# A change to a kernel

A Trainium2 kernel in Tile. Each change is traced through the code before it is run; then its result is given, and at the end why.

## The inputs

From the reference program:

~~~python
kernel_name = 'mk_decoder_postln_d1_seqx_r4_1c490b'
~~~

The reference program's inputs, by name, type and shape:

~~~text
x: float32 [16, 256, 512]
fside_S2_0: float32 [256]
ctx_2048: float32 [16, 256, 512]
L0_attn_w_norm: float32 [512]
L0_attn_W_in: float32 [2576, 512]
L0_attn_w_conv: float32 [1024, 1, 4]
L0_attn_dt_bias: float32 [16]
L0_attn_A_log: float32 [16]
L0_attn_W_h2i: float32 [1024, 16]
L0_attn_W_out: float32 [512, 1024]
L0_xattn_k: float32 [32, 512]
L0_ffn_W: float32 [512, 512]
L0_ffn_b: float32 [512]
L0_ffn_lora_A: float32 [8, 16, 512]
L0_ffn_lora_B: float32 [8, 512, 16]
L0_ffn_gate_w: float32 [8, 512]
L0_ffn_gate_b: float32 [8]
~~~

## The kernel

This version passes the check below. Parts that the changes do not touch are left out, as marked.

~~~python
from contextlib import ExitStack
import concourse.bass as bass
import concourse.tile as tile
from concourse import mybir
from concourse.masks import make_identity
from concourse._compat import with_exitstack
F32 = mybir.dt.float32
AF = mybir.ActivationFunctionType
ALU = mybir.AluOpType
AX = mybir.AxisListType
PSUM = bass.MemoryType.PSUM
P = 128
B, S, D = 16, 256, 512
KD = D // P
NTOK = B * S
DI = 1024
NI = DI // P
H1, NST = 16, 16
HT = H1 * NST // P
HH = P // NST
RMS_EPS = 1.1920929e-07
LN_EPS = 1e-05
GT = 512
TT = GT // P
GB = GT // S
NH = 8
HX = S // NH
NL = D // P
NE, R = 8, 16
ER = NE * R
def layer_norm_stats(nc, pool, nhalf, src, tag):
    st = pool.tile([P, 6], F32, tag=f"st_{tag}", name=f"st_{tag}")
    nc.vector.bn_stats(st, src)
    mv = pool.tile([P, 2], F32, tag=f"mv_{tag}", name=f"mv_{tag}")
    nc.vector.bn_aggr(mv, st)
    ve = pool.tile([P, 1], F32, tag=f"ve_{tag}", name=f"ve_{tag}")
    nc.vector.tensor_scalar_add(ve, mv[:, 1:2], LN_EPS)
    rs = pool.tile([P, 1], F32, tag=f"rs_{tag}", name=f"rs_{tag}")
    nc.gpsimd.tensor_tensor(rs, ve, nhalf[:, 0:1], ALU.pow)
    return mv, rs
# ... lines 41 to 65 left out
):
    nc = tc.nc
    const = ctx.enter_context(tc.tile_pool(name="const", bufs=1))
    ident = const.tile([P, P], F32, name="ident")
    make_identity(nc, ident)
    nhalf = const.tile([P, TT], F32, name="nhalf")
    nc.gpsimd.memset(nhalf, -0.5)
    ctx.enter_context(tc.manual_schedule())
    dram = ctx.enter_context(tc.tile_pool(name="dram", bufs=1, space=bass.MemoryType.DRAM))
    SH = S // P
    first = [dram.tile([B, P, D], F32, name=f"first{i}") for i in range(SH)]
    wp = ctx.enter_context(tc.tile_pool(name="w", bufs=1))
    big = ctx.enter_context(tc.tile_pool(name="big", bufs=2))
    q2 = ctx.enter_context(tc.tile_pool(name="q2", bufs=2))
    q3 = ctx.enter_context(tc.tile_pool(name="q3", bufs=3))
    ps_t = ctx.enter_context(tc.tile_pool(name="ps_t", bufs=2, space=PSUM))
    ps_s = ctx.enter_context(tc.tile_pool(name="ps_s", bufs=2, space=PSUM))
    def load_T(h):
        T = q2.tile([P, D], F32, tag="T", name="T")
        nc.sync.dma_start(T, toep[h])
        return T
    def load_c(h):
        cT = q3.tile([P, NL, P], F32, tag="cT", name="cT")
        nc.sync.dma_start(cT, ctxT[h].rearrange("(c p) t -> p c t", p=P))
        return cT
    def load_v(h):
        vn = q3.tile([P, D], F32, tag="vn", name="vn", bufs=1)
        sh, hs = divmod(h, P // NH)
        nc.sync.dma_start(vn, first[sh][:, hs * NH : (hs + 1) * NH, :])
        return vn
    def turned_v(vn):
        tr = ps_t.tile([P, NL, P], F32, tag="tr", name="tr")
        for lc in range(NL):
            nc.tensor.transpose(tr[:, lc, :], vn[:, lc * P : (lc + 1) * P], ident)
        vT = q2.tile([P, NL, P], F32, tag="vT", name="vT")
        nc.scalar.copy(vT, tr)
        return vT
    def new_kv():
        return big.tile([P, NL, B, NH, NH], F32, tag="big", name="kv")
    def products(vT, cT, kv, mb):
        nc.vector.tensor_tensor(
            kv[:, mb],
            vT[:, mb].rearrange("p (b i) -> p b i", i=NH).unsqueeze(2)
            .to_broadcast([P, B, NH, NH]),
            cT[:, mb].rearrange("p (b j) -> p b j", j=NH).unsqueeze(3)
            .to_broadcast([P, B, NH, NH]),
            ALU.mult,
        )
    with ExitStack() as s1:
        w1 = s1.enter_context(tc.tile_pool(name="w1", bufs=1))
        xp = s1.enter_context(tc.tile_pool(name="x1", bufs=2 * TT))
        p1 = s1.enter_context(tc.tile_pool(name="p1", bufs=1))
        p2 = s1.enter_context(tc.tile_pool(name="p2", bufs=2))
        gp = s1.enter_context(tc.tile_pool(name="gp", bufs=NI))
        ps_mm = s1.enter_context(tc.tile_pool(name="ps_mm", bufs=4, space=PSUM))
        xg = x.rearrange("b (c p) d -> (b c) p d", p=P)
        xTg = xT.rearrange("(k p) n -> p k n", p=P)
        NG = NTOK // GT
        def load_x(g):
            xs = []
            for t in range(TT):
                xt = xp.tile([P, D], F32, tag="xt", name="xt")
                nc.sync.dma_start(xt, xg[g * TT + t])
                xs.append(xt)
            return xs
        xnT = p1.tile([P, KD, GT], F32, name="xnT")
# ... lines 132 to 137 left out
        XT = p1.tile([P, 4, 2, S], F32, name="XT")
        for i in range(4):
            Xs[f"T{i + 1}"] = XT[:, i]
        def load_xT(g, queue):
            queue.dma_start(xnT, xTg[:, :, g * GT : (g + 1) * GT])
        A11, A12, A22, S3, S1, S2, S4 = range(7)
        def token_sums(eng):
            eng.tensor_tensor(Xs["T1"], Xs["12"], Xs["11"], ALU.subtract)
            eng.tensor_tensor(Xs["T2"], Xs["22"], Xs["T1"], ALU.subtract)
            eng.tensor_tensor(Xs["T3"], Xs["22"], Xs["12"], ALU.subtract)
            eng.tensor_tensor(Xs["T4"], Xs["21"], Xs["T2"], ALU.subtract)
        def weight_sums(eng, w, p):
            eng.tensor_tensor(w[:, p, S1], w[:, p, S3], w[:, p, A22], ALU.add)
            eng.tensor_tensor(w[:, p, S2], w[:, p, S1], w[:, p, A11], ALU.subtract)
            eng.tensor_tensor(w[:, p, S3], w[:, p, A11], w[:, p, S3], ALU.subtract)
            eng.tensor_tensor(w[:, p, S4], w[:, p, A12], w[:, p, S2], ALU.subtract)
        xs_next = load_x(0)
        wn = wp.tile([P, KD], F32, name="wn")
        nc.scalar.dma_start(wn, w_norm.rearrange("(k p) -> p k", p=P))
        load_xT(0, nc.scalar)
        w_xi = big.tile([P, NI // 2, 7, 2, P], F32, tag="big", name="w_xi")
        for p in range(NI // 2):
            nc.sync.dma_start(w_xi[:, p, 0:4], Wxi[:, p])
        wc = w1.tile([P, NI, 4], F32, name="wc")
        nc.scalar.dma_start(wc, w_conv.rearrange("(c p) o k -> p c (o k)", p=P))
        w_dt = w1.tile([P, KD, 2 * H1], F32, name="w_dt")
        nc.scalar.dma_start(w_dt, WdtT.rearrange("(k p) t -> p k t", p=P))
        dtb = w1.tile([P, H1], F32, name="dtb")
        nc.sync.dma_start(dtb, dt_bias.partition_broadcast(P))
        expA = w1.tile([P, H1], F32, name="expA")
        nc.sync.dma_start(expA, A_log.partition_broadcast(P))
        w_z = big.tile([P, NI // 2, 7, 2, P], F32, tag="big", name="w_z")
        for p in range(NI // 2):
            nc.sync.dma_start(w_z[:, p, 0:4], Wz[:, p])
        w_bc = w1.tile([P, 2, 7, 2, P], F32, name="w_bc")
        nc.sync.dma_start(w_bc[:, :, 0:4], Wbc)
        w_h = w1.tile([P, 2, P], F32, name="w_h")
# ... lines 175 to 180 left out
        w_o = w1.tile([P, NI, D], F32, name="w_o")
        nc.sync.dma_start(w_o, WoutT.rearrange("(c p) d -> p c d", p=P))
        xis = [p1.tile([P, GB, S + 3], F32, name=f"xi{i}") for i in range(4)]
        for t in xis:
            nc.gpsimd.memset(t[:, :, 0:3], 0.0)
        mean = w1.tile([P, 2, NST], F32, name="mean")
# ... lines 187 to 189 left out
        sel = w1.tile([P, HT, 4, 2 * H1], F32, name="sel")
        nc.gpsimd.memset(sel, 0.0)
        def bank():
            return ps_mm.tile([P, 512], F32, tag="mm", name="mm")
        def product(ps, w, p, a, b, start=False, stop=False, upon=False):
            for kc in range(2):
                nc.tensor.matmul(
                    ps,
                    w[:, p, a, kc, :],
                    Xs[b][:, kc, :],
                    start=start and kc == 0,
                    stop=stop and kc == 1,
                    skip_group_check=upon,
                )
        def first_products(w, p, third):
            al, be = [
                ps_s.tile([P, 512], F32, tag="s", name="s") if third else bank() for _ in range(2)
            ]
            product(al[:, 0:S], w, p, A11, "11", start=True)
            product(al[:, S:], w, p, S2, "T2", stop=True)
            product(be[:, 0:S], w, p, S1, "T1", start=True)
            product(be[:, S:], w, p, S3, "T3", stop=True)
            return al, be
        def first_sums(al, be, to):
            u = p2.tile([P, S], F32, tag="u", name="u", bufs=3)
            nc.scalar.copy(u, al[:, 0:S])
            nc.vector.tensor_tensor(u, u, al[:, S:], ALU.add)
            nc.vector.tensor_tensor(to[3], u, be[:, S:], ALU.add)
            nc.vector.tensor_tensor(to[3], to[3], be[:, 0:S], ALU.add)
            return u
        def last_products(al, be, w, p):
            product(al[:, 0:S], w, p, A12, "21", upon=True)
            product(be[:, 0:S], w, p, S4, "22", upon=True)
            product(be[:, S:], w, p, A22, "T4", upon=True)
        def last_sums(al, be, u, to, func):
            nc.scalar.activation(to[0], al[:, 0:S], func)
            nc.vector.tensor_tensor(to[1], u, be[:, 0:S], ALU.add)
            nc.vector.tensor_tensor(to[2], u, be[:, S:], ALU.add)
        def rms(xs):
            ss = p2.tile([P, TT], F32, tag="ss", name="ss")
            for t in range(TT):
                sq = p2.tile([P, D], F32, tag="acc", name="sq", bufs=6)
                nc.scalar.activation(sq, xs[t], AF.Square, accum_out=ss[:, t : t + 1])
            ms = p2.tile([P, TT], F32, tag="ms", name="ms")
            nc.vector.tensor_scalar(ms, ss, 1.0 / D, RMS_EPS, ALU.mult, ALU.add)
            rstd = p2.tile([P, TT], F32, tag="rstd", name="rstd")
            nc.gpsimd.tensor_tensor(rstd, ms, nhalf, ALU.pow)
            return rstd
        def along_tokens(rstd):
            ps = ps_t.tile([P, GT], F32, tag="tr", name="rt")
            for t in range(TT):
                nc.tensor.matmul(
                    ps[:, t * P : (t + 1) * P],
                    rstd[:, t : t + 1].to_broadcast([P, P]),
                    ident,
                    start=True,
                    stop=True,
                )
            return ps
        def normed(rt):
            for kc in range(KD):
                nc.vector.scalar_tensor_tensor(
                    xnT[:, kc, :], xnT[:, kc, :], wn[:, kc : kc + 1], rt, ALU.mult, ALU.mult
                )
        bcs = [P, TT, H1]
        def dt_heads():
            d32 = ps_t.tile([P, P], F32, tag="tr", name="d32")
            for kc in range(KD):
                for q in range(TT):
                    nc.tensor.matmul(
                        d32[32 * q : 32 * (q + 1), :],
                        w_dt[:, kc, :],
                        xnT[:, kc, q * P : (q + 1) * P],
                        start=(kc == 0),
                        stop=(kc == KD - 1),
                    )
            dsb = p1.tile([P, P], F32, tag="dsb", name="dsb")
            nc.scalar.copy(dsb, d32)
            return dsb
        def widened(src, ht):
            wide = p2.tile([P, TT, HH, NST], F32, tag="wide", name="wide")
            nc.gpsimd.tensor_copy(
                wide,
                src[:, :, ht * HH : (ht + 1) * HH]
                .unsqueeze(3)
                .to_broadcast([P, TT, HH, NST]),
            )
            return wide
        def small(name):
            return p1.tile(bcs, F32, tag=name, name=name)
        def decays(dsb):
            dtok = ps_t.tile([P, TT, 2 * H1], F32, tag="tr", name="dtok")
            nc.tensor.transpose(dtok.rearrange("p t h -> p (t h)"), dsb, ident)
            dt, ab, e = small("dt"), small("ab"), small("e")
            nc.vector.tensor_tensor(
                dt, dtok[:, :, 0:H1], dtb.unsqueeze(1).to_broadcast(bcs), ALU.add
            )
            nc.vector.tensor_scalar(ab, dt, -1.0, None, ALU.mult)
            nc.vector.tensor_tensor(ab, ab, dt, ALU.max)
            nc.scalar.activation(e, ab, AF.Exp, scale=-1.0)
            yield
            u1, lg = small("u1"), small("lg")
            nc.vector.tensor_scalar_add(u1, e, 1.0)
            nc.scalar.activation(lg, u1, AF.Ln)
            yield
            same = small("same")
            nc.vector.tensor_scalar(same, u1, 1.0, None, ALU.is_equal)
            nc.vector.tensor_tensor(lg, lg, same, ALU.add)
            nc.vector.tensor_scalar_add(u1, u1, -1.0)
            nc.vector.tensor_tensor(u1, u1, same, ALU.add)
            nc.vector.reciprocal(u1, u1)
            nc.vector.tensor_tensor(lg, lg, u1, ALU.mult)
            nc.vector.tensor_tensor(lg, lg, e, ALU.mult)
            nc.vector.tensor_scalar(dt, dt, 0.0, None, ALU.max)
            nc.vector.tensor_tensor(dt, dt, lg, ALU.add)
            dA = small("dA")
            nc.vector.tensor_tensor(dA, dt, expA.unsqueeze(1).to_broadcast(bcs), ALU.mult)
            nc.scalar.activation(dA, dA, AF.Exp, scale=-1.0)
            dts[:] = [dt, dA]
            wides[:] = [widened(dt, 0), widened(dA, 0)]
            yield
        dts, wides = [], []
        def spread(wide):
            ps = ps_t.tile([P, GT], F32, tag="tr", name="bc")
            for t in range(TT):
                nc.tensor.transpose(
                    ps[:, t * P : (t + 1) * P],
                    wide[:, t].rearrange("p h n -> p (h n)"),
                    ident,
                )
            return ps
# ... lines 321 to 338 left out
        heads = {}
        for g in range(NG):
# ... lines 341 to 344 left out
            else:
                Ts, cTs = [load_T(0), load_T(1)], [load_c(0), load_c(1)]
            accs, zs, silus = [], [], []
            def places(kind, p):
                if kind == "x":
                    two = [t[:, :, 3:] for t in (xis[2 * p % 4], xis[2 * p % 4 + 1])]
                    return [t[:, b, :] for t in two for b in range(GB)]
                if kind == "z":
                    two = [gp.tile([P, GT], F32, tag="zs", name="zs") for _ in range(2)]
                    zs.extend(two)
                else:
                    two = [p2.tile([P, GT], F32, tag=kind, name=kind) for _ in range(2)]
                    (Bs if kind == "b" else Cs).extend(two)
                return [t[:, b * S : (b + 1) * S] for t in two for b in range(GB)]
            Bs, Cs = [], []
            def mixed(c):
                xi = xis[c % 4]
                acc = p2.tile([P, GB, S], F32, tag="acc", name="acc", bufs=6)
                nc.vector.tensor_scalar(acc, xi[:, :, 3:], wc[:, c, 3:4], None, ALU.mult)
                for k in range(2, -1, -1):
                    nc.vector.scalar_tensor_tensor(
                        acc, xi[:, :, k : k + S], wc[:, c, k : k + 1], acc, ALU.mult, ALU.add
                    )
                accs.append(acc)
                silus.append(acc)
            def head_means(ht):
                xm = ps_t.tile([P, GT], F32, tag="tr", name="xm")
# ... lines 372 to 379 left out
                m = p2.tile([P, GT], F32, tag="acc", name="m", bufs=6)
                nc.scalar.copy(m, xm)
                return m
            def states(ht, m, dtS, dAS):
                nc.vector.tensor_tensor(m, m, dtS, ALU.mult)
                nc.vector.tensor_tensor(Bs[ht], Bs[ht], m, ALU.mult)
                for b in range(GB):
                    one = Bs[ht][:, b * S : (b + 1) * S]
                    nc.vector.tensor_tensor_scan(
                        one, dAS[:, b * S : (b + 1) * S], one, 0.0, ALU.mult, ALU.add
                    )
            def outputs(ht):
                nc.vector.tensor_tensor(Bs[ht], Bs[ht], Cs[ht], ALU.mult)
# ... lines 393 to 398 left out
            def finish_products():
                kind, p, al, be, u, to = before
                last_products(al, be, kinds[kind], p)
            def finish_sums():
                kind, p, al, be, u, to = before
                last_sums(al, be, u, to, AF.Silu if kind == "z" else AF.Copy)
                ready, silus[:] = silus[:], []
                for acc in ready:
                    nc.scalar.activation(acc, acc, AF.Silu)
                if kind == "x":
                    mixed(2 * p)
                    mixed(2 * p + 1)
                if kind == "z":
                    nc.scalar.activation(to[1], to[1], AF.Silu)
                    nc.scalar.activation(zs[2 * p + 1], zs[2 * p + 1], AF.Silu)
            for i, (kind, p) in enumerate(order):
# ... lines 415 to 423 left out
                if i == 9:
                    yps = ps_t.tile([P, GT], F32, tag="tr", name="yps")
# ... lines 426 to 435 left out
                if i == 8:
                    dAS = spread(wides[1])
                to = places(kind, p)
                u = first_sums(al, be, to)
                if before is not None:
# ... lines 441 to 449 left out
                if i == 9:
                    yT = p2.tile([P, GT], F32, tag="wide", name="yT")
                    nc.scalar.copy(yT, yps)
# ... lines 453 to 458 left out
            def spread_heads(cc):
                pss = []
                for q in range(4):
                    ps = bank()
                    nc.tensor.matmul(
                        ps,
                        w_h[32 * q : 32 * (q + 1), cc, :],
                        yT[32 * q : 32 * (q + 1), :],
                        start=True,
                        stop=True,
                    )
                    pss.append(ps)
                return pss
            def gated(cc, pss):
                for q in range(4):
                    z = zs[4 * cc + q]
                    nc.vector.tensor_tensor(z, z, pss[q], ALU.mult)
            pss = spread_heads(0)
            finish_products()
            finish_sums()
            gated(0, pss)
            gated(1, spread_heads(1))
            if more:
                load_xT(g + 1, nc.sync)
            for n, t in enumerate(range(TT) if more else (0, 2, 1, 3)):
                ps = bank()
                for c in range(NI):
# ... lines 486 to 492 left out
                    if not more and n == 3 and c == 3:
                        heads["vT"] = turned_v(heads["vn"].pop(0))
                        heads["vn"] = [load_v(1)]
                if not more and n == 3:
                    heads["kv"] = new_kv()
                    for mb in range(NL):
                        products(heads["vT"], cTs[0], heads["kv"], mb)
# ... lines 500 to 510 left out
                if more and n > 0:
                    next(parts)
                if not more and n == 1:
                    heads["vn"] = [load_v(0)]
                if g == 0 and n == 0:
                    skip_bc = wp.tile([P, S], F32, name="skip_bc")
                    nc.sync.dma_start(skip_bc, skip.partition_broadcast(P))
                    w_gl = wp.tile([P, KD, NE + ER], F32, name="w_gl")
                    nc.sync.dma_start(w_gl, WglT.rearrange("(k p) e -> p k e", p=P))
                    w_f = wp.tile([P, KD, D], F32, name="w_f")
                    nc.sync.dma_start(w_f, WffnT.rearrange("(k p) o -> p k o", p=P))
                    w_lb = wp.tile([ER, D], F32, name="w_lb")
                    nc.sync.dma_start(w_lb, loraB)
                    b_bc = wp.tile([P, D], F32, name="b_bc")
                    nc.sync.dma_start(b_bc, b_ffn.partition_broadcast(P))
                    gb_bc = wp.tile([P, NE], F32, name="gb_bc")
                    nc.sync.dma_start(gb_bc, gate_b.partition_broadcast(P))
                    tri = wp.tile([P, NE, NE], F32, name="tri")
# ... lines 529 to 531 left out
                    share = wp.tile([P, P], F32, name="share")
                    nc.gpsimd.memset(share, 1.0 / D)
            if g == 1:
                for kc in range(KD):
                    own = w_f[:, kc, kc * P : (kc + 1) * P]
                    nc.vector.tensor_tensor(own, own, ident, ALU.add)
                for w, cols in ((w_f, D), (w_gl, NE + ER)):
                    ps = bank()
                    for kc in range(KD):
                        nc.tensor.matmul(
# ... lines 542 to 551 left out
    with ExitStack() as s2:
        p2 = s2.enter_context(tc.tile_pool(name="r2", bufs=2, reuse_waits="tile"))
        ps_y = s2.enter_context(
            tc.tile_pool(name="ps_y", bufs=2, space=PSUM, reuse_waits="tile")
        )
        full = [P, NL * B, NH]
        def skip_sums(h, vT, cT):
            cf = cT.rearrange("p c (b i) -> p (c b) i", i=NH)
            vf = vT.rearrange("p c (b i) -> p (c b) i", i=NH)
            sk = p2.tile(full, F32, tag="sk", name="sk")
            nc.gpsimd.tensor_tensor(
                sk,
                cf,
                skip_bc[:, h * NH : (h + 1) * NH].unsqueeze(1).to_broadcast(full),
                ALU.mult,
            )
            nc.gpsimd.tensor_tensor(sk, sk, vf, ALU.mult)
            ws = p2.tile([P, NL * B], F32, tag="ws", name="ws")
            nc.vector.tensor_reduce(ws, sk, AX.X, ALU.add)
            return ws
        def skip_and_residual(vT, cT, ws):
            cf = cT.rearrange("p c (b i) -> p (c b) i", i=NH)
            vf = vT.rearrange("p c (b i) -> p (c b) i", i=NH)
            o = p2.tile([P, NL, P], F32, tag="o", name="o")
            of = o.rearrange("p c (b i) -> p (c b) i", i=NH)
            nc.gpsimd.tensor_tensor(of, cf, ws.unsqueeze(2).to_broadcast(full), ALU.mult)
            nc.gpsimd.tensor_tensor(of, of, vf, ALU.add)
            return o
        def convolve(T, kv, lb):
            kvf = kv.rearrange("p c b j i -> p c (b j i)")
            y = ps_y.tile([P, 2, 512], F32, tag="y", name="y")
            for half in range(2):
                for mb in range(lb + 1):
                    nc.tensor.matmul(
                        y[:, half, :],
                        T[:, (lb - mb) * P : (lb - mb + 1) * P],
                        kvf[:, mb, half * 512 : (half + 1) * 512],
                        start=(mb == 0),
                        stop=(mb == lb),
                    )
            return y
        def contract(y, cT, red, lb):
            pr = p2.tile([P, P, NH], F32, tag="pr", name="pr")
            nc.vector.tensor_tensor(
                pr.rearrange("p (b j) i -> p b j i", j=NH),
                y.rearrange("p a (b j i) -> p (a b) j i", j=NH, i=NH),
                cT[:, lb].rearrange("p (b i) -> p b i", i=NH).unsqueeze(2)
                .to_broadcast([P, B, NH, NH]),
                ALU.mult,
            )
            nc.vector.tensor_reduce(red[:, lb], pr, AX.X, ALU.add)
        def centred_squares(src, total, tag):
            nm = p2.tile([P, 1], F32, tag=f"nm_{tag}", name=f"nm_{tag}")
            nc.gpsimd.tensor_scalar(nm, total, -1.0 / D, None, ALU.mult)
            sq = p2.tile([P, D], F32, tag="sq", name="sq")
            var = p2.tile([P, 1], F32, tag=f"var_{tag}", name=f"var_{tag}")
            nc.scalar.activation(sq, src, AF.Square, bias=nm, accum_out=var)
            rs = p2.tile([P, 1], F32, tag=f"rs_{tag}", name=f"rs_{tag}")
            nc.gpsimd.tensor_scalar(var, var, 1.0 / D, LN_EPS, ALU.mult, ALU.add)
            nc.gpsimd.tensor_tensor(rs, var, nhalf[:, 0:1], ALU.pow)
            return nm, rs
        def transposed(src):
            tr = ps_t.tile([P, KD, P], F32, tag="tr", name="tr")
            for kc in range(KD):
                nc.tensor.transpose(tr[:, kc, :], src[kc], ident)
            return tr
        def gates(gl, rs):
            lg = p2.tile([P, NE], F32, tag="lg", name="lg")
            nc.vector.scalar_tensor_tensor(lg, gl[:, 0:NE], rs, gb_bc, ALU.mult, ALU.add)
            nm = p2.tile([P, 1], F32, tag="nm", name="nm")
            nc.vector.tensor_reduce(nm, lg, AX.X, ALU.max, negate=True)
            ex = p2.tile([P, NE], F32, tag="ex", name="ex")
            nc.scalar.activation(ex, lg, AF.Exp, bias=nm)
            sq = [P, NE, NE]
            own = lg.unsqueeze(2).to_broadcast(sq)
            other = lg.unsqueeze(1).to_broadcast(sq)
            cmp = p2.tile([P, NE, 2, NE], F32, tag="cmp", name="cmp")
            nc.vector.tensor_tensor(cmp[:, :, 1, :], other, own, ALU.is_equal)
            nc.vector.tensor_tensor(cmp[:, :, 0, :], other, own, ALU.is_gt)
            nc.vector.tensor_tensor(cmp[:, :, 1, :], cmp[:, :, 1, :], tri, ALU.mult)
            rank = p2.tile([P, NE], F32, tag="rank", name="rank")
            nc.vector.tensor_reduce(rank, cmp, AX.XY, ALU.add)
            den = p2.tile([P, 1], F32, tag="den", name="den")
            nc.vector.scalar_tensor_tensor(
                ex, rank, 1.5, ex, ALU.is_lt, ALU.mult, accum_out=den
            )
            nc.vector.reciprocal(den, den)
            xa = p2.tile([P, NE, R], F32, tag="xa", name="xa")
            nc.vector.scalar_tensor_tensor(
                xa,
                gl[:, NE:].rearrange("p (e r) -> p e r", r=R),
                den,
                ex.unsqueeze(2).to_broadcast([P, NE, R]),
                ALU.mult,
                ALU.mult,
            )
            return xa
        def finish(h, base, rs):
            x3 = p2.tile([P, D], F32, tag="x3", name="x3")
            total = p2.tile([P, 1], F32, tag="sum_c", name="sum_c")
            nc.vector.scalar_tensor_tensor(
                x3, base, rs, b_bc, ALU.mult, ALU.add, accum_out=total
            )
            nm, rs = centred_squares(x3, total, "c")
            nb = p2.tile([P, 1], F32, tag="nb", name="nb")
            nc.gpsimd.tensor_tensor(nb, nm, rs, ALU.mult)
            res = p2.tile([P, D], F32, tag="res", name="res")
            nc.scalar.activation(res, x3, AF.Identity, bias=nb, scale=rs)
            nc.sync.dma_start(out[h * P : (h + 1) * P, :], res)
        vT_next, kv_next, vns = heads["vT"], heads["kv"], heads["vn"]
        ws_next = skip_sums(0, vT_next, cTs[0])
        last = None
        for h in range(HX + 1):
            on, nxt, ff = h < HX, h + 1 < HX, last is not None
            if on:
                T, cT, vT, kv, ws = Ts.pop(0), cTs.pop(0), vT_next, kv_next, ws_next
                red = p2.tile([P, NL, P], F32, tag="red", name="red")
                if nxt:
                    vT_next = turned_v(vns.pop(0))
                    if h + 2 < HX:
                        vns.append(load_v(h + 2))
                        cTs.append(load_c(h + 2))
                y = convolve(T, kv, 3)
            if ff:
                o_f, red_f, y0_f, cT_f = last
                contract(y0_f, cT_f, red_f, 0)
                nc.vector.tensor_tensor(o_f, o_f, red_f, ALU.add)
            if on:
                o = skip_and_residual(vT, cT, ws)
                if nxt:
                    cT_n = cTs[0]
                    kv_next = new_kv()
                    products(vT_next, cT_n, kv_next, 0)
                    products(vT_next, cT_n, kv_next, 1)
                contract(y, cT, red, 3)
            if ff:
                tr = transposed([o_f[:, lc, :] for lc in range(NL)])
                src = tr.rearrange("p c l -> p (c l)")
                sq = p2.tile([P, D], F32, tag="sq", name="sq")
                total = p2.tile([P, 1], F32, tag="sum_b", name="sum_b")
                nc.scalar.activation(sq, src, AF.Identity, accum_out=total)
                _, rs = centred_squares(src, total, "b")
                gl = ps_s.tile([P, NE + ER], F32, tag="s", name="gl")
                for kc in range(KD):
                    nc.tensor.matmul(
                        gl, o_f[:, kc, :], w_gl[:, kc, :], start=(kc == 0), stop=(kc == KD - 1)
                    )
            if on:
                y = convolve(T, kv, 2)
                if nxt:
                    products(vT_next, cT_n, kv_next, 2)
            if ff:
                xa = gates(gl, rs)
                base = ps_s.tile([P, D], F32, tag="s", name="base")
                for kc in range(KD):
                    nc.tensor.matmul(
                        base, o_f[:, kc, :], w_f[:, kc, :], start=(kc == 0), stop=False
                    )
            if on:
                contract(y, cT, red, 2)
                y = convolve(T, kv, 1)
            if nxt:
                products(vT_next, cT_n, kv_next, 3)
                ws_next = skip_sums(h + 1, vT_next, cT_n)
            if ff:
                xat = ps_s.tile([ER, P], F32, tag="s", name="xat")
                nc.tensor.transpose(xat, xa.rearrange("p e r -> p (e r)"), ident)
                xaT = p2.tile([ER, P], F32, tag="xaT", name="xaT")
                nc.scalar.copy(xaT, xat)
            if on:
                contract(y, cT, red, 1)
                y = convolve(T, kv, 0)
                if h + 2 < HX:
                    Ts.append(load_T(h + 2))
            if ff:
                nc.tensor.matmul(base, xaT, w_lb, start=False, stop=True)
                finish(h - 1, base, rs)
            last = (o, red, y, cT) if on else None
def kernel(**inputs):
    import numpy as np
    import concourse.bacc as bacc
    from concourse.bass_utils import run_bass_kernel_spmd
    a = {n: np.asarray(v) for n, v in inputs.items()}
    k = a["L0_xattn_k"]
    kpad = np.zeros((HX, P + D), k.dtype)
    kpad[:, P:] = k
    rows = np.arange(D)[None, :] - np.arange(P)[:, None]
    toep = kpad[:, np.where(rows < 0, 0, rows + P)]
    W_in = a["L0_attn_W_in"]
    def pairs(w):
        w = w.reshape(-1, 2, P, 2, 2, P).transpose(5, 0, 1, 3, 4, 2)
        return np.stack([w[:, :, 0, 0], w[:, :, 0, 1], w[:, :, 1, 1], w[:, :, 1, 0]], axis=2)
    lora_A = a["L0_ffn_lora_A"].reshape(ER, D)
    given = {
        "x": a["x"],
        "xT": a["x"].reshape(NTOK, D).T,
        "ctxT": a["ctx_2048"].reshape(B, HX, NH, D).transpose(1, 3, 0, 2).reshape(HX, D, P),
        "skip": a["fside_S2_0"],
        "toep": toep,
        "w_norm": a["L0_attn_w_norm"],
        "Wxi": pairs(W_in[DI : 2 * DI]),
        "Wz": pairs(W_in[0:DI]),
        "Wbc": pairs(W_in[2 * DI + H1 :]),
        "WdtT": W_in[2 * DI : 2 * DI + 2 * H1].T,
        "w_conv": a["L0_attn_w_conv"],
        "dt_bias": a["L0_attn_dt_bias"],
        "A_log": a["L0_attn_A_log"],
        "Wh2iT": a["L0_attn_W_h2i"].T,
        "WoutT": a["L0_attn_W_out"].T,
        "WffnT": a["L0_ffn_W"].T,
        "b_ffn": a["L0_ffn_b"],
        "WglT": np.concatenate([a["L0_ffn_gate_w"], lora_A], axis=0).T,
        "gate_b": a["L0_ffn_gate_b"],
        "loraB": a["L0_ffn_lora_B"].transpose(0, 2, 1).reshape(ER, D),
    }
    nc = bacc.Bacc("TRN2", target_bir_lowering=False, num_devices=1)
    arrays, args = {}, []
    for name, v in given.items():
        v = np.ascontiguousarray(v)
        arrays[f"in_{name}"] = v
        args.append(
            nc.dram_tensor(f"in_{name}", v.shape, mybir.dt.from_np(v.dtype), kind="ExternalInput").ap()
        )
    args.append(nc.dram_tensor("out_0", (NTOK, D), F32, kind="ExternalOutput").ap())
    with tile.TileContext(nc) as tc:
        decoder_kernel(tc, *args)
    r = run_bass_kernel_spmd(nc, [arrays], core_ids=[0])
    got = r.results[0]["out_0"].reshape(HX, B, NH, D)
    return np.ascontiguousarray(got.transpose(1, 0, 2, 3)).reshape(B, S, D)
~~~

## The check

Each version is built for the chip and then run in the instruction-level simulator with its race detector on. The run must end, and the outputs must be finite and agree with the reference within bounds. A version can fail by a data race, a semaphore race, a deadlock, NaN or inf, wrong values, a read of memory that it has not written, or a refusal by the build. The simulator fills memory that was never written with NaN and refuses most reads of bytes that still belong to an earlier tile. Tile gives a tile its slot at its first write; tiles of one tag take their slots in the order in which the code first writes them, while other ready work may be reordered; a deadlock over slots is found when the kernel is built.

## Change 1, to the kernel above

~~~diff
--- before.py
+++ after.py
@@ -27,6 +27,16 @@
 HX = S // NH
 NL = D // P
 NE, R = 8, 16
+HP = P // 2
+BLOCKS_IN, SWAPPED_IN = (2, 1, 0, 3), (1, 3)
+BLOCKS_OUT, SWAPPED_OUT = (0, 3, 2, 1), (2, 3)
+PLACE = {0: (0, 0), 2: (0, 1), 3: (1, 0), 1: (1, 1)}
+PAIRS = ((2, 0), (3, 0), (3, 1), (2, 1), (3, 2), (1, 0))
+QUADRANTS = (
+    (0, 0, 0), (3, 1, 0), (0, 0, 1), (3, 1, 1),
+    (2, 0, 0), (1, 1, 0), (2, 0, 1), (1, 1, 1),
+    (3, 0, 0), (2, 1, 0), (1, 0, 1), (0, 1, 1),
+)
 ER = NE * R
 def layer_norm_stats(nc, pool, nhalf, src, tag):
     st = pool.tile([P, 6], F32, tag=f"st_{tag}", name=f"st_{tag}")
@@ -80,13 +90,16 @@
     q3 = ctx.enter_context(tc.tile_pool(name="q3", bufs=3))
     ps_t = ctx.enter_context(tc.tile_pool(name="ps_t", bufs=2, space=PSUM))
     ps_s = ctx.enter_context(tc.tile_pool(name="ps_s", bufs=2, space=PSUM))
+    NQ, BQ = 4, B // 4
     def load_T(h):
-        T = q2.tile([P, D], F32, tag="T", name="T")
+        both = big.tile([P, NQ * NL * BQ * NH * NH + 10 * P], F32, tag="big", name="kv")
+        kv, T = both[:, 0 : NQ * NL * BQ * NH * NH], both[:, NQ * NL * BQ * NH * NH :]
+        T = T.rearrange("p (k l) -> p k l", l=P)
         nc.sync.dma_start(T, toep[h])
-        return T
+        return kv.rearrange("p (q k b j i) -> p q (k b) j i", q=NQ, k=NL, j=NH, i=NH), T
     def load_c(h):
-        cT = q3.tile([P, NL, P], F32, tag="cT", name="cT")
-        nc.sync.dma_start(cT, ctxT[h].rearrange("(c p) t -> p c t", p=P))
+        cT = q3.tile([P, NQ, 6, BQ * NH], F32, tag="cT", name="cT")
+        nc.sync.dma_start(cT, ctxT[h])
         return cT
     def load_v(h):
         vn = q3.tile([P, D], F32, tag="vn", name="vn", bufs=1)
@@ -95,20 +108,20 @@
         return vn
     def turned_v(vn):
         tr = ps_t.tile([P, NL, P], F32, tag="tr", name="tr")
-        for lc in range(NL):
-            nc.tensor.transpose(tr[:, lc, :], vn[:, lc * P : (lc + 1) * P], ident)
-        vT = q2.tile([P, NL, P], F32, tag="vT", name="vT")
-        nc.scalar.copy(vT, tr)
+        for k, blk in enumerate(BLOCKS_IN):
+            nc.tensor.transpose(tr[:, k, :], vn[:, blk * P : (blk + 1) * P], ident)
+        vT = q2.tile([P, NQ, NL, BQ * NH], F32, tag="vT", name="vT")
+        nc.scalar.copy(
+            vT.rearrange("p q k t -> p k q t"), tr.rearrange("p k (q t) -> p k q t", q=NQ)
+        )
         return vT
-    def new_kv():
-        return big.tile([P, NL, B, NH, NH], F32, tag="big", name="kv")
-    def products(vT, cT, kv, mb):
-        nc.vector.tensor_tensor(
-            kv[:, mb],
-            vT[:, mb].rearrange("p (b i) -> p b i", i=NH).unsqueeze(2)
-            .to_broadcast([P, B, NH, NH]),
-            cT[:, mb].rearrange("p (b j) -> p b j", j=NH).unsqueeze(3)
-            .to_broadcast([P, B, NH, NH]),
+    def products(vT, cT, kv, q):
+        full = [P, NL * BQ, NH, NH]
+        return nc.vector.tensor_tensor(
+            kv[:, q],
+            vT[:, q].rearrange("p k (b i) -> p (k b) i", i=NH).unsqueeze(2).to_broadcast(full),
+            cT[:, q, 0:NL].rearrange("p k (b j) -> p (k b) j", j=NH).unsqueeze(3)
+            .to_broadcast(full),
             ALU.mult,
         )
     with ExitStack() as s1:
@@ -343,7 +356,7 @@
             if more:
                 xs_next = load_x(g + 1)
             else:
-                Ts, cTs = [load_T(0), load_T(1)], [load_c(0), load_c(1)]
+                cTs = [load_c(0), load_c(1)]
             accs, zs, silus = [], [], []
             def places(kind, p):
                 if kind == "x":
@@ -437,6 +450,9 @@
                     dAS = spread(wides[1])
                 to = places(kind, p)
                 u = first_sums(al, be, to)
+                if i == 9:
+                    yT = p2.tile([P, GT], F32, tag="wide", name="yT")
+                    nc.scalar.copy(yT, yps)
                 if before is not None:
                     finish_sums()
                 if i == 7:
@@ -447,9 +463,6 @@
                     outputs(1)
                     if more:
                         rstd = rms(xs_next)
-                if i == 9:
-                    yT = p2.tile([P, GT], F32, tag="wide", name="yT")
-                    nc.scalar.copy(yT, yps)
                 before = (kind, p, al, be, u, to)
                 if g == 0:
                     if i == 1:
@@ -475,8 +488,8 @@
                     nc.vector.tensor_tensor(z, z, pss[q], ALU.mult)
             pss = spread_heads(0)
             finish_products()
+            gated(0, pss)
             finish_sums()
-            gated(0, pss)
             gated(1, spread_heads(1))
             if more:
                 load_xT(g + 1, nc.sync)
@@ -494,9 +507,8 @@
                         heads["vT"] = turned_v(heads["vn"].pop(0))
                         heads["vn"] = [load_v(1)]
                 if not more and n == 3:
-                    heads["kv"] = new_kv()
-                    for mb in range(NL):
-                        products(heads["vT"], cTs[0], heads["kv"], mb)
+                    for q in range(NQ):
+                        products(heads["vT"], cTs[0], kvs[0][0], q)
                 if more and n == 1:
                     parts = decays(dt_heads())
                 r = xs[t]
@@ -512,6 +524,7 @@
                     next(parts)
                 if not more and n == 1:
                     heads["vn"] = [load_v(0)]
+                    kvs = [load_T(0), load_T(1)]
                 if g == 0 and n == 0:
                     skip_bc = wp.tile([P, S], F32, name="skip_bc")
                     nc.sync.dma_start(skip_bc, skip.partition_broadcast(P))
@@ -533,8 +546,14 @@
                     nc.gpsimd.memset(share, 1.0 / D)
             if g == 1:
                 for kc in range(KD):
-                    own = w_f[:, kc, kc * P : (kc + 1) * P]
-                    nc.vector.tensor_tensor(own, own, ident, ALU.add)
+                    blk = BLOCKS_OUT[kc]
+                    own = w_f[:, kc, blk * P : (blk + 1) * P]
+                    if blk in SWAPPED_OUT:
+                        for a, b in ((0, HP), (HP, 0)):
+                            half = own[:, a : a + HP]
+                            nc.vector.tensor_tensor(half, half, ident[:, b : b + HP], ALU.add)
+                    else:
+                        nc.vector.tensor_tensor(own, own, ident, ALU.add)
                 for w, cols in ((w_f, D), (w_gl, NE + ER)):
                     ps = bank()
                     for kc in range(KD):
@@ -554,52 +573,94 @@
         ps_y = s2.enter_context(
             tc.tile_pool(name="ps_y", bufs=2, space=PSUM, reuse_waits="tile")
         )
-        full = [P, NL * B, NH]
-        def skip_sums(h, vT, cT):
-            cf = cT.rearrange("p c (b i) -> p (c b) i", i=NH)
-            vf = vT.rearrange("p c (b i) -> p (c b) i", i=NH)
+        full = [P, NQ * NL * BQ, NH]
+        def skip_sums(h, kv):
             sk = p2.tile(full, F32, tag="sk", name="sk")
+            own = kv.rearrange("p q k j i -> p (q k) (j i)")[:, :, 0 : NH * NH : NH + 1]
             nc.gpsimd.tensor_tensor(
                 sk,
-                cf,
+                own,
                 skip_bc[:, h * NH : (h + 1) * NH].unsqueeze(1).to_broadcast(full),
                 ALU.mult,
             )
-            nc.gpsimd.tensor_tensor(sk, sk, vf, ALU.mult)
-            ws = p2.tile([P, NL * B], F32, tag="ws", name="ws")
-            nc.vector.tensor_reduce(ws, sk, AX.X, ALU.add)
+            return sk
+        def skip_sum(sk):
+            ws = p2.tile([P, NQ, NL * BQ], F32, tag="ws", name="ws")
+            nc.vector.tensor_reduce(ws.rearrange("p q k -> p (q k)"), sk, AX.X, ALU.add)
             return ws
-        def skip_and_residual(vT, cT, ws):
-            cf = cT.rearrange("p c (b i) -> p (c b) i", i=NH)
-            vf = vT.rearrange("p c (b i) -> p (c b) i", i=NH)
-            o = p2.tile([P, NL, P], F32, tag="o", name="o")
-            of = o.rearrange("p c (b i) -> p (c b) i", i=NH)
-            nc.gpsimd.tensor_tensor(of, cf, ws.unsqueeze(2).to_broadcast(full), ALU.mult)
-            nc.gpsimd.tensor_tensor(of, of, vf, ALU.add)
+        def skip_and_residual(vT, cT, ws, behind):
+            t = p2.tile([P, NQ, NL * BQ, NH], F32, tag="sk", name="t")
+            shape = [P, NQ, NL * BQ, NH]
+            ins = nc.gpsimd.tensor_tensor(
+                t,
+                cT[:, :, 0:NL].rearrange("p q k (b j) -> p q (k b) j", j=NH),
+                ws.unsqueeze(3).to_broadcast(shape),
+                ALU.mult,
+            )
+            if behind is not None:
+                wait_for(ins, behind)
+            t = t.rearrange("p q (k b) j -> p q k (b j)", k=NL)
+            o = p2.tile([P, NQ, NL, BQ * NH], F32, tag="o", name="o")
+            nc.gpsimd.tensor_tensor(o[:, :, 0:2], t[:, :, 2:4], vT[:, :, 2:4], ALU.add)
+            for a, b in ((0, HP), (HP, 0)):
+                nc.gpsimd.tensor_tensor(
+                    o[b : b + HP, :, 2:4],
+                    t[a : a + HP, :, 0:2],
+                    vT[a : a + HP, :, 0:2],
+                    ALU.add,
+                )
             return o
-        def convolve(T, kv, lb):
-            kvf = kv.rearrange("p c b j i -> p c (b j i)")
-            y = ps_y.tile([P, 2, 512], F32, tag="y", name="y")
-            for half in range(2):
-                for mb in range(lb + 1):
-                    nc.tensor.matmul(
-                        y[:, half, :],
-                        T[:, (lb - mb) * P : (lb - mb + 1) * P],
-                        kvf[:, mb, half * 512 : (half + 1) * 512],
-                        start=(mb == 0),
-                        stop=(mb == lb),
-                    )
-            return y
-        def contract(y, cT, red, lb):
+        def wait_for(ins, other):
+            tc.add_manual_dep(
+                ins.ins,
+                other.ins.name,
+                mybir.DependencyInfo(
+                    mybir.DependencyClass.Sync, mybir.DependencyReason.DATA
+                ),
+                reason="order",
+            )
+        def new_y():
+            return ps_y.tile([P, 2, 2, NL * BQ * NH * NH // 4], F32, tag="y", name="y")
+        def upper(y, kv, T, q):
+            begun = set()
+            for n, (lb, mb) in enumerate(PAIRS):
+                bank, pos = PLACE[lb]
+                nc.tensor.matmul(
+                    y[:, bank, pos, :],
+                    T[:, n, :],
+                    kv[:, q, BLOCKS_IN.index(mb) * BQ : (BLOCKS_IN.index(mb) + 1) * BQ]
+                    .rearrange("p b j i -> p (b j i)"),
+                    start=bank not in begun,
+                    stop=n in (3, 5),
+                    skip_group_check=True,
+                )
+                begun.add(bank)
+        def diagonal(y, kv, T, q):
+            for lb, r, c in QUADRANTS:
+                bank, pos = PLACE[lb]
+                k = BLOCKS_IN.index(lb)
+                rows, cols = slice(r * HP, (r + 1) * HP), slice(c * HP, (c + 1) * HP)
+                nc.tensor.matmul(
+                    y[cols, bank, pos, :],
+                    T[rows, len(PAIRS) + lb, cols],
+                    kv[rows, q, k * BQ : (k + 1) * BQ].rearrange("p b j i -> p (b j i)"),
+                    start=False,
+                    stop=False,
+                    skip_group_check=True,
+                )
+        def contract(y, cT, red, q):
             pr = p2.tile([P, P, NH], F32, tag="pr", name="pr")
+            shape = [P, 2, 2, BQ, NH, NH]
             nc.vector.tensor_tensor(
-                pr.rearrange("p (b j) i -> p b j i", j=NH),
-                y.rearrange("p a (b j i) -> p (a b) j i", j=NH, i=NH),
-                cT[:, lb].rearrange("p (b i) -> p b i", i=NH).unsqueeze(2)
-                .to_broadcast([P, B, NH, NH]),
+                pr.rearrange("p (m k b j) i -> p m k b j i", m=2, k=2, j=NH),
+                y.rearrange("p k m (b j i) -> p m k b j i", j=NH, i=NH),
+                cT[:, q, 2:6].rearrange("p (m k) (b i) -> p m k b i", m=2, i=NH).unsqueeze(4)
+                .to_broadcast(shape),
                 ALU.mult,
             )
-            nc.vector.tensor_reduce(red[:, lb], pr, AX.X, ALU.add)
+            nc.vector.tensor_reduce(
+                red[:, q].rearrange("p k t -> p (k t)"), pr, AX.X, ALU.add
+            )
         def centred_squares(src, total, tag):
             nm = p2.tile([P, 1], F32, tag=f"nm_{tag}", name=f"nm_{tag}")
             nc.gpsimd.tensor_scalar(nm, total, -1.0 / D, None, ALU.mult)
@@ -658,94 +719,123 @@
             res = p2.tile([P, D], F32, tag="res", name="res")
             nc.scalar.activation(res, x3, AF.Identity, bias=nb, scale=rs)
             nc.sync.dma_start(out[h * P : (h + 1) * P, :], res)
-        vT_next, kv_next, vns = heads["vT"], heads["kv"], heads["vn"]
-        ws_next = skip_sums(0, vT_next, cTs[0])
+        vT_next, vns = heads["vT"], heads["vn"]
+        sk_next = skip_sums(0, kvs[0][0])
+        ws_next = skip_sum(sk_next)
+        vT_after = turned_v(vns.pop(0))
+        vns.append(load_v(2))
+        cTs.append(load_c(2))
         last = None
         for h in range(HX + 1):
             on, nxt, ff = h < HX, h + 1 < HX, last is not None
             if on:
-                T, cT, vT, kv, ws = Ts.pop(0), cTs.pop(0), vT_next, kv_next, ws_next
-                red = p2.tile([P, NL, P], F32, tag="red", name="red")
-                if nxt:
-                    vT_next = turned_v(vns.pop(0))
-                    if h + 2 < HX:
-                        vns.append(load_v(h + 2))
-                        cTs.append(load_c(h + 2))
-                y = convolve(T, kv, 3)
+                (kv, T), cT, vT, ws = kvs.pop(0), cTs.pop(0), vT_next, ws_next
+                red = p2.tile([P, NQ, NL, BQ * NH], F32, tag="red", name="red")
+                y0 = new_y()
+                upper(y0, kv, T, 0)
             if ff:
-                o_f, red_f, y0_f, cT_f = last
-                contract(y0_f, cT_f, red_f, 0)
-                nc.vector.tensor_tensor(o_f, o_f, red_f, ALU.add)
-            if on:
-                o = skip_and_residual(vT, cT, ws)
-                if nxt:
-                    cT_n = cTs[0]
-                    kv_next = new_kv()
-                    products(vT_next, cT_n, kv_next, 0)
-                    products(vT_next, cT_n, kv_next, 1)
-                contract(y, cT, red, 3)
-            if ff:
-                tr = transposed([o_f[:, lc, :] for lc in range(NL)])
+                o_f, red_f, y_f, cT_f = last
+                contract(y_f, cT_f, red_f, 3)
+                o_l = p2.tile([P, NL, P], F32, tag="ol", name="ol")
+                nc.vector.tensor_tensor(
+                    o_l.rearrange("p k (q t) -> p k q t", q=NQ),
+                    o_f.rearrange("p q k t -> p k q t"),
+                    red_f.rearrange("p q k t -> p k q t"),
+                    ALU.add,
+                )
+                tr = transposed([o_l[:, lc, :] for lc in range(NL)])
                 src = tr.rearrange("p c l -> p (c l)")
                 sq = p2.tile([P, D], F32, tag="sq", name="sq")
                 total = p2.tile([P, 1], F32, tag="sum_b", name="sum_b")
                 nc.scalar.activation(sq, src, AF.Identity, accum_out=total)
                 _, rs = centred_squares(src, total, "b")
+            behind = None
+            if nxt:
+                kv_n, cT_n, vT_next = kvs[0][0], cTs[0], vT_after
+                products(vT_next, cT_n, kv_n, 0)
+                behind = products(vT_next, cT_n, kv_n, 1)
+            if on:
+                y1 = new_y()
+                upper(y1, kv, T, 1)
+                diagonal(y0, kv, T, 0)
+                diagonal(y1, kv, T, 1)
+                o = skip_and_residual(vT, cT, ws, behind)
+                contract(y0, cT, red, 0)
+                contract(y1, cT, red, 1)
+            if ff:
                 gl = ps_s.tile([P, NE + ER], F32, tag="s", name="gl")
                 for kc in range(KD):
                     nc.tensor.matmul(
-                        gl, o_f[:, kc, :], w_gl[:, kc, :], start=(kc == 0), stop=(kc == KD - 1)
+                        gl, o_l[:, kc, :], w_gl[:, kc, :], start=(kc == 0), stop=(kc == KD - 1)
                     )
-            if on:
-                y = convolve(T, kv, 2)
-                if nxt:
-                    products(vT_next, cT_n, kv_next, 2)
-            if ff:
-                xa = gates(gl, rs)
                 base = ps_s.tile([P, D], F32, tag="s", name="base")
                 for kc in range(KD):
                     nc.tensor.matmul(
-                        base, o_f[:, kc, :], w_f[:, kc, :], start=(kc == 0), stop=False
+                        base, o_l[:, kc, :], w_f[:, kc, :], start=(kc == 0), stop=False
                     )
+                xa = gates(gl, rs)
+            if nxt:
+                products(vT_next, cT_n, kv_n, 2)
+                products(vT_next, cT_n, kv_n, 3)
+                sk_next = skip_sums(h + 1, kv_n)
             if on:
-                contract(y, cT, red, 2)
-                y = convolve(T, kv, 1)
-            if nxt:
-                products(vT_next, cT_n, kv_next, 3)
-                ws_next = skip_sums(h + 1, vT_next, cT_n)
+                y2, y3 = new_y(), new_y()
+                upper(y2, kv, T, 2)
+                upper(y3, kv, T, 3)
             if ff:
                 xat = ps_s.tile([ER, P], F32, tag="s", name="xat")
                 nc.tensor.transpose(xat, xa.rearrange("p e r -> p (e r)"), ident)
                 xaT = p2.tile([ER, P], F32, tag="xaT", name="xaT")
                 nc.scalar.copy(xaT, xat)
             if on:
-                contract(y, cT, red, 1)
-                y = convolve(T, kv, 0)
-                if h + 2 < HX:
-                    Ts.append(load_T(h + 2))
+                diagonal(y2, kv, T, 2)
+                diagonal(y3, kv, T, 3)
+                contract(y2, cT, red, 2)
             if ff:
                 nc.tensor.matmul(base, xaT, w_lb, start=False, stop=True)
                 finish(h - 1, base, rs)
-            last = (o, red, y, cT) if on else None
+            if nxt:
+                ws_next = skip_sum(sk_next)
+            if h + 2 < HX:
+                vT_after = turned_v(vns.pop(0))
+                kvs.append(load_T(h + 2))
+                if h + 3 < HX:
+                    vns.append(load_v(h + 3))
+                    cTs.append(load_c(h + 3))
+            last = (o, red, y3, cT) if on else None
 def kernel(**inputs):
     import numpy as np
     import concourse.bacc as bacc
     from concourse.bass_utils import run_bass_kernel_spmd
     a = {n: np.asarray(v) for n, v in inputs.items()}
     k = a["L0_xattn_k"]
+    def places(blk, swapped):
+        return blk * P + (np.arange(P) + (HP if blk in swapped else 0)) % P
     kpad = np.zeros((HX, P + D), k.dtype)
     kpad[:, P:] = k
-    rows = np.arange(D)[None, :] - np.arange(P)[:, None]
-    toep = kpad[:, np.where(rows < 0, 0, rows + P)]
+    lags = np.stack(
+        [
+            places(lb, SWAPPED_OUT)[None, :] - places(mb, SWAPPED_IN)[:, None]
+            for lb, mb in PAIRS + tuple((i, i) for i in range(NL))
+        ],
+        axis=1,
+    )
+    toep = kpad[:, np.where(lags < 0, 0, lags + P)]
+    order_in = np.concatenate([places(i, SWAPPED_IN) for i in range(NL)])
+    rows_out = np.concatenate([places(i, SWAPPED_OUT) for i in BLOCKS_OUT])
+    ctx = a["ctx_2048"].reshape(4, B // 4, HX, NH, D)
+    blocks = [places(i, SWAPPED_IN) for i in BLOCKS_IN]
+    blocks += [places(i, SWAPPED_OUT) for i in BLOCKS_OUT[2:]]
+    ctxT = np.stack([ctx[..., i] for i in blocks]).transpose(3, 5, 1, 0, 2, 4)
     W_in = a["L0_attn_W_in"]
     def pairs(w):
         w = w.reshape(-1, 2, P, 2, 2, P).transpose(5, 0, 1, 3, 4, 2)
         return np.stack([w[:, :, 0, 0], w[:, :, 0, 1], w[:, :, 1, 1], w[:, :, 1, 0]], axis=2)
     lora_A = a["L0_ffn_lora_A"].reshape(ER, D)
     given = {
-        "x": a["x"],
+        "x": a["x"][..., order_in],
         "xT": a["x"].reshape(NTOK, D).T,
-        "ctxT": a["ctx_2048"].reshape(B, HX, NH, D).transpose(1, 3, 0, 2).reshape(HX, D, P),
+        "ctxT": ctxT.reshape(HX, P, 4, 6, B // 4 * NH),
         "skip": a["fside_S2_0"],
         "toep": toep,
         "w_norm": a["L0_attn_w_norm"],
@@ -757,10 +847,10 @@
         "dt_bias": a["L0_attn_dt_bias"],
         "A_log": a["L0_attn_A_log"],
         "Wh2iT": a["L0_attn_W_h2i"].T,
-        "WoutT": a["L0_attn_W_out"].T,
-        "WffnT": a["L0_ffn_W"].T,
+        "WoutT": a["L0_attn_W_out"].T[:, order_in],
+        "WffnT": a["L0_ffn_W"].T[rows_out],
         "b_ffn": a["L0_ffn_b"],
-        "WglT": np.concatenate([a["L0_ffn_gate_w"], lora_A], axis=0).T,
+        "WglT": np.concatenate([a["L0_ffn_gate_w"], lora_A], axis=0).T[rows_out],
         "gate_b": a["L0_ffn_gate_b"],
         "loraB": a["L0_ffn_lora_B"].transpose(0, 2, 1).reshape(ER, D),
     }
~~~

### Trace

1. Hunks in order.
- Constants: block orders, `PLACE`, `PAIRS`, `QUADRANTS`.
- `load_T`: `kv` and `T` share one `big` tile of 4096+1280 floats. `cT` becomes [P,4,6,32].
- `turned_v`, `products`: reordered blocks, one product per quarter q.
- Stage 1: `load_T` leaves the head of the last group; the `yT` copy moves up; `gated(0, pss)` moves above `finish_sums()`; `kvs` is loaded at n==1; the identity is added to `w_f` in permuted form.
- Stage 2: `skip_sums` reads the diagonal of `kv`; `skip_and_residual` shifts partitions; `wait_for`; `y` is [P,2,2,256] in `ps_y`; new `upper`, `diagonal`, `contract`; new tag `ol`; loop reordered.
- Host: permuted `toep`, `ctxT`, `x` and weights.

2. Does `gated(0, pss)` read an unfinished `zs`? It touches `zs[0..3]`. The last `finish_sums` for kind "z" touches `zs[2p]`, `zs[2p+1]`. With ten items (i to 9, four x, four z, b, c), the move is safe when the last item is z with p=3 (zs[6], zs[7]) or is not z. `order` is left out. The earlier `yT` copy depends on `yps`, written in left-out lines before `places`. The bodies of `head_means` and the `yps` matmuls are left out too. Nothing printed shows a fault here.

3. `big` slots, bufs=2. `w_xi` and `w_z` are 4·7·2·128 = 7168 floats, larger than 5376, so the tag does not grow. `load_T(0)`, `load_T(1)` at n==1 of the last group take those slots; all products on `w_xi`, `w_z` are issued before the n loop. In stage 2, `load_T(h+2)` at the end of trip h needs the slot of kv(h), whose last readers are `diagonal(y3, ...)` earlier in that trip. No cycle.

4. `cT` slots, bufs=3. c0, c1, c2 are live before the loop. `load_c(h+3)` at the end of trip h needs the slot of c(h), released only after `contract(y_f, cT_f, red_f, 3)` at the head of trip h+1. Does that contract wait on anything behind the load? It needs y3(h) and c(h) only. On the sync queue the instructions behind the load are the `out` store of trip h+1 and later loads; `load_v(h+3)` is issued before it. The first reader of c(h+3) is in trip h+2. The wait resolves.

5. `vT` slots, bufs=2: `turned_v` for h+2 at the end of trip h needs vT(h), last read in `skip_and_residual` of trip h. `ps_y`, two slots of two banks: y0(h) takes the slot of y2(h-1), already contracted; y1(h) takes that of y3(h-1), contracted at the head of trip h. y2, y3 follow the contracts of y0, y1. Tag `sk`: sk(h) is reduced, then t(h), then sk(h+1); two slots suffice. PSUM stays at 2+2+4 banks.

6. Written bits in `upper`. Pairs 0..5 write lb 2,3,3,2,3,1, that is (bank,pos) (0,1),(1,0),(1,0),(0,1),(1,0),(1,1). `start=bank not in begun` is true for n=0 and n=1, on all 128 partitions. The Trainium skill, PSUM, states that such a matmul clears the bits of the whole bank and that a later write without the flag overwrites where the bit is clear. So lb1 at n=5 overwrites. lb0 at (0,0) is first written in `diagonal`: (0,0,0) overwrites partitions 0–63, (0,0,1) overwrites 64–127, and (0,1,1) adds. Values accumulate properly and every byte of `y` is written.

7. Skipped quadrants. lb0, no swap: (1,0) has lags all negative. lb1, input swapped: row half 0 holds 64..127, column half 0 holds 0..63, so (0,0) is zero and skipped. lb2, output swapped: (1,1) is skipped, rows 64..127 against columns 0..63. lb3, both swapped: (0,1) is skipped. All four match `QUADRANTS`.

8. Layouts. `contract` orders (m=pos, k=bank): 0,3,2,1, equal to `BLOCKS_OUT`. `cT[:, q, 2:6]` holds block 0, block 3 swapped, block 2 swapped, block 1 plain, matching the output layout. `o[:, :, 0:2]` takes input slots 2,3 (block 0, block 3 swapped). `o` slots 2,3 take input block 2 (plain, needs swap) and block 1 (swapped, needs unswap) by the half exchange. `rows_out` and the `w_f` identity halves agree. The diagonal step `NH + 1` gives v_i·c_i as before. The arithmetic holds.

9. Row tiles in `diagonal`. `T[rows, ...]` and `kv[rows, ...]` start at partition 0 or 64 with K=64, so r picks the row tile. The Trainium skill, PSUM, warns that two TensorE writes from different row tiles into one bank and quadrant collide and need software synchronisation; between two TensorE instructions Tile gives queue order only. The sequence as (bank, r, c):
1 (0,0,0); 2 (1,1,0); 3 (0,0,1); 4 (1,1,1); 5 (0,0,0); 6 (1,1,0); 7 (0,0,1); 8 (1,1,1); 9 (1,0,0); 10 (0,1,0); 11 (1,0,1); 12 (0,1,1).
Entries 1–8 keep row tile 0 on bank 0 and row tile 1 on bank 1. Entry 9, `(3, 0, 0)`, writes bank 1, partitions 0–63, from row tile 0; entry 6, `(1, 1, 0)`, wrote bank 1, partitions 0–63, from row tile 1. Entry 10, `(2, 1, 0)`, meets entry 5 likewise in bank 0; 11 meets 8, and 12 meets 7. Is there a wait between them? All are writes to one tile `y`; `wait_for` is applied only to the GpSimd instruction behind `products`. The Trainium skill, TensorE, says matmuls on distinct tiles run concurrently, starting a few nanoseconds apart, so issue order does not keep entries 6 and 9 apart. This is an unordered bank conflict, first in `diagonal(y0, kv, T, 0)` at h=0, and in every call after.

10. Remaining operands. The GpSimd add reads `t` and `vT` at the same start partition and writes `o[b : b + HP]` at the other half; all are SBUF. Whether this shift is accepted is not settled by the printed lines. `contract` builds views with five free dimensions; for `pr` they merge to one, for `y` to (m, k, 256), for `cT` to (m k b), broadcast j, i, each within the instruction's dimensions if merged. A refusal here is possible, not shown. SBUF growth is small: `cT` +1 KiB ×3, `ol` 4 KiB, less the 4 KiB of tag `T`.

11. Weighing. Slots, bits and layouts close. A build refusal on the wide views or the partition shift would come first but is only possible. The row-tile switch within one bank at entries 9–12 of `QUADRANTS` follows from the printed lines on every schedule. The forecast is a PSUM bank conflict in the first `diagonal` call.

Verdict before the run: it fails with a data race (chance of passing: 30 in 100).

### Result

The version failed with a data race.

~~~text
PsumBankConflict: PSUM bank conflict (core 0): PE WRITE(y_4692) and the earlier PE WRITE(y_4692) both use PSUM bank 5, partitions 0-31, and nothing orders them: the earlier instruction is PE instruction #1850 and engine PE is only synchronized with PE instructions through #1828. PSUM collision: two Tensor Engine matmuls from different row tiles (stationary operands at SBUF partitions 64 and 0, tiling mode 64x64) write the same PSUM bank quadrant (partitions 0-63 and 0-63) without ordering. The PE array runs different row tiles of one tiling mode concurrently; on trn2 this is NRT error 1004 (PSUM_COLLISION) at 4 or more fp32 columns per matmul and silently wrong sums at 1-2 columns.
Prior Instruction I-4713 :  PE Matmult out=[dt.float32@y_4692_set+768:[[1024, 64], [1, 256]]] in=[dt.float32@kv_4607_set+344320:[[5376, 64], [1, 256]], dt.float32@kv_4607_set+349056:[[5376, 64], [1, 64]]] start_tensor_calc=False stop_tensor_calc=False tile_size=(64, 64) tile_position=(64, 0) 
Current Instruction I-4716 :  PE Matmult out=[dt.float32@y_4692_set+512:[[1024, 64], [1, 256]]] in=[dt.float32@kv_4607_set+768:[[5376, 64], [1, 256]], dt.float32@kv_4607_set+5248:[[5376, 64], [1, 64]]] start_tensor_calc=False stop_tensor_calc=False tile_size=(64, 64) tile_position=(0, 0) 
~~~

## Trying a fix

Step 9 found this fault. `y_4692_set+768` from partition 64 is lb 1, entry `(1, 1, 0)`; `+512` from partition 0 is lb 3, entry `(3, 0, 0)`. Both write bank 5. A repair must keep each bank and quadrant to one row tile within the 64x64 mode.

~~~diff
--- before.py
+++ after.py
@@ -34,7 +34,6 @@
 PAIRS = ((2, 0), (3, 0), (3, 1), (2, 1), (3, 2), (1, 0))
 QUADRANTS = (
-    (0, 0, 0), (3, 1, 0), (0, 0, 1), (3, 1, 1),
-    (2, 0, 0), (1, 1, 0), (2, 0, 1), (1, 1, 1),
-    (3, 0, 0), (2, 1, 0), (1, 0, 1), (0, 1, 1),
+    (0, 0, 2, 1), (3, 0, 2, 0), (2, 0, 2, 0), (1, 0, 2, 1),
+    (0, 0, 1, 0), (3, 1, 2, 1), (2, 0, 1, 1), (1, 1, 2, 0),
 )
 ER = NE * R
@@ -637,8 +636,8 @@
                 begun.add(bank)
         def diagonal(y, kv, T, q):
-            for lb, r, c in QUADRANTS:
+            for lb, r, e, c in QUADRANTS:
                 bank, pos = PLACE[lb]
                 k = BLOCKS_IN.index(lb)
-                rows, cols = slice(r * HP, (r + 1) * HP), slice(c * HP, (c + 1) * HP)
+                rows, cols = slice(r * HP, e * HP), slice(c * HP, (c + 1) * HP)
                 nc.tensor.matmul(
                     y[cols, bank, pos, :],
~~~

Column halves that need both row halves now take one 128-row matmul. The four left are 64x64: bank 0 only from row tile 0, bank 1 only from row tile 1. The same twelve quadrants are summed. The new risk is the change from 128x64 to 64x64 within one bank, a kind of change `upper` to `diagonal` already makes. The GpSimd partition shift may hide a second fault, since cores there read partitions that others wrote; passing is somewhat likelier. Chance of passing: 66 in 100.

The patched version passed the check.

The run confirms that the collision report is gone and that the sums agree. Keeping each bank and quadrant to one row tile was not the only possible repair, as the try said: a real wait between the two row tiles' writes would also meet the rule. The patch cures the fault: no wait is added, and within the 64x64 mode each bank meets one row tile. It gives up part of the row split: eight of the twelve quadrants now go in four 128-row matmuls. The passage from 128x64 to 64x64 in one bank passed the check, but the patched version was not run on a chip.

## Why change 1 failed

The rule comes from the Trainium skill, PSUM: different row tiles of one tiling mode may not write one bank and quadrant together unless software orders them. Between two TensorE writes to one tile, Tile gives queue order only. The old `convolve` used all 128 rows, and `spread_heads` gives each row tile its own `bank()`. A chip would be harmed too: at 256 fp32 columns the skill page gives error 1004 (not run on a chip).

The trace in hindsight. Step 9 decided it. Its other pairs (10 with 5, 11 with 8, 12 with 7) follow from `QUADRANTS` and are not reported; the new list removes them as well. The offsets show q=0; h=0 is likely.

Step 2 rested on a guess at the left-out `order`. Step 10's doubts, the GpSimd partition shift and the wide `contract` views, are settled for the build and simulator: the patched version keeps both and passed. They are not run on a chip.

To carry over. When a change splits matmuls into row tiles that write one PSUM tile, list (bank, row tile, output quadrant) in issue order. Wherever a bank and quadrant passes from one row tile to another of the same tiling mode, look for a real wait, since PE queue order does not separate them. Where an output needs both row halves, one matmul over all the rows avoids the passage.
